# DRAM round trip of the pairwise dot products: one sample-minor layout and shared store/load helpers for every unit, plus a re-interleaved tail on the tensor engine

A Trainium2 kernel in raw Bass, reviewed for correctness before it was run.

## The reference

~~~python
import numpy as np
import jax
import jax.numpy as jnp
def _softmax(x, axis=-1):
    return jax.nn.softmax(x, axis=axis)
def _gelu(x):
    return jax.nn.gelu(x, approximate=True)
def _silu(x):
    return jax.nn.silu(x)
def _sigmoid(x):
    return jax.nn.sigmoid(x)
def _layernorm(x, axis=-1, eps=1e-05):
    m = jnp.mean(x, axis=axis, keepdims=True)
    v = jnp.var(x, axis=axis, keepdims=True)
    return (x - m) / jnp.sqrt(v + eps)
def _scatter_add(tgt, idx, src, axis=0):
    return tgt.at[idx].add(src)
def _segment_sum(src, seg, n):
    return jax.ops.segment_sum(src, seg, n)
kernel_name = 'mk_dlrm_tower_d1_rec_r8_31a26a'
def setup_inputs(seed: int=0):
    np.random.seed(seed)
    _w = jnp.asarray
    def _rec_inputs():
        import jax
        import jax.numpy as jnp
        _tk = jax.random.key(seed)
        ids = jnp.stack([jax.random.randint(jax.random.fold_in(_tk, 200 + f), (2048,), 0, v, jnp.int32) for f, v in enumerate([12500, 12500, 1000, 1250, 12500, 12500, 1000, 1000, 1250, 12500, 1000, 125000, 12500, 12500, 1250, 12500, 1000, 12500, 1250, 1000, 1000, 1000, 1000, 1000, 1000, 1000])], axis=1)
        tbl_0 = 0.05 * jax.random.normal(jax.random.fold_in(_tk, 500 + 0), (12500, 128), jnp.float32)
        tbl_1 = 0.05 * jax.random.normal(jax.random.fold_in(_tk, 500 + 1), (12500, 128), jnp.float32)
        tbl_2 = 0.05 * jax.random.normal(jax.random.fold_in(_tk, 500 + 2), (1000, 128), jnp.float32)
        tbl_3 = 0.05 * jax.random.normal(jax.random.fold_in(_tk, 500 + 3), (1250, 128), jnp.float32)
        tbl_4 = 0.05 * jax.random.normal(jax.random.fold_in(_tk, 500 + 4), (12500, 128), jnp.float32)
        tbl_5 = 0.05 * jax.random.normal(jax.random.fold_in(_tk, 500 + 5), (12500, 128), jnp.float32)
        tbl_6 = 0.05 * jax.random.normal(jax.random.fold_in(_tk, 500 + 6), (1000, 128), jnp.float32)
        tbl_7 = 0.05 * jax.random.normal(jax.random.fold_in(_tk, 500 + 7), (1000, 128), jnp.float32)
        tbl_8 = 0.05 * jax.random.normal(jax.random.fold_in(_tk, 500 + 8), (1250, 128), jnp.float32)
        tbl_9 = 0.05 * jax.random.normal(jax.random.fold_in(_tk, 500 + 9), (12500, 128), jnp.float32)
        tbl_10 = 0.05 * jax.random.normal(jax.random.fold_in(_tk, 500 + 10), (1000, 128), jnp.float32)
        tbl_11 = 0.05 * jax.random.normal(jax.random.fold_in(_tk, 500 + 11), (125000, 128), jnp.float32)
        tbl_12 = 0.05 * jax.random.normal(jax.random.fold_in(_tk, 500 + 12), (12500, 128), jnp.float32)
        tbl_13 = 0.05 * jax.random.normal(jax.random.fold_in(_tk, 500 + 13), (12500, 128), jnp.float32)
        tbl_14 = 0.05 * jax.random.normal(jax.random.fold_in(_tk, 500 + 14), (1250, 128), jnp.float32)
        tbl_15 = 0.05 * jax.random.normal(jax.random.fold_in(_tk, 500 + 15), (12500, 128), jnp.float32)
        tbl_16 = 0.05 * jax.random.normal(jax.random.fold_in(_tk, 500 + 16), (1000, 128), jnp.float32)
        tbl_17 = 0.05 * jax.random.normal(jax.random.fold_in(_tk, 500 + 17), (12500, 128), jnp.float32)
        tbl_18 = 0.05 * jax.random.normal(jax.random.fold_in(_tk, 500 + 18), (1250, 128), jnp.float32)
        tbl_19 = 0.05 * jax.random.normal(jax.random.fold_in(_tk, 500 + 19), (1000, 128), jnp.float32)
        tbl_20 = 0.05 * jax.random.normal(jax.random.fold_in(_tk, 500 + 20), (1000, 128), jnp.float32)
        tbl_21 = 0.05 * jax.random.normal(jax.random.fold_in(_tk, 500 + 21), (1000, 128), jnp.float32)
        tbl_22 = 0.05 * jax.random.normal(jax.random.fold_in(_tk, 500 + 22), (1000, 128), jnp.float32)
        tbl_23 = 0.05 * jax.random.normal(jax.random.fold_in(_tk, 500 + 23), (1000, 128), jnp.float32)
        tbl_24 = 0.05 * jax.random.normal(jax.random.fold_in(_tk, 500 + 24), (1000, 128), jnp.float32)
        tbl_25 = 0.05 * jax.random.normal(jax.random.fold_in(_tk, 500 + 25), (1000, 128), jnp.float32)
        _rk = jax.random.fold_in(_tk, 7)
        r_dense = -0.000520686 + 1.00062 * jax.random.normal(jax.random.fold_in(_rk, 101), (2048, 128), jnp.float32)
        W_top1 = 0.0456912 * jax.random.normal(jax.random.fold_in(_tk, 801), (479, 512), jnp.float32)
        W_top2 = 0.0441942 * jax.random.normal(jax.random.fold_in(_tk, 802), (512, 256), jnp.float32)
        W_top3 = 0.0625 * jax.random.normal(jax.random.fold_in(_tk, 803), (256, 1), jnp.float32)
        b_top1 = jnp.zeros((512,), jnp.float32)
        b_top2 = jnp.zeros((256,), jnp.float32)
        return (r_dense, ids, tbl_0, tbl_1, tbl_2, tbl_3, tbl_4, tbl_5, tbl_6, tbl_7, tbl_8, tbl_9, tbl_10, tbl_11, tbl_12, tbl_13, tbl_14, tbl_15, tbl_16, tbl_17, tbl_18, tbl_19, tbl_20, tbl_21, tbl_22, tbl_23, tbl_24, tbl_25, W_top1, b_top1, W_top2, b_top2, W_top3)
    r_dense, ids, tbl_0, tbl_1, tbl_2, tbl_3, tbl_4, tbl_5, tbl_6, tbl_7, tbl_8, tbl_9, tbl_10, tbl_11, tbl_12, tbl_13, tbl_14, tbl_15, tbl_16, tbl_17, tbl_18, tbl_19, tbl_20, tbl_21, tbl_22, tbl_23, tbl_24, tbl_25, W_top1, b_top1, W_top2, b_top2, W_top3 = _rec_inputs()
    def _L0_rec_setup():
        import jax, jax.numpy as jnp
        import numpy as np
        B, NUM_EMBS, D = (2048, 26, 128)
        key = jax.random.key(seed)
        k1, k2 = jax.random.split(key)
        dense = jax.random.normal(k1, (B, D), dtype=jnp.float32)
        embs = jax.random.normal(k2, (B, NUM_EMBS, D), dtype=jnp.float32)
        return {'dense': dense, 'embs': embs}
    _L0_rec_all = _L0_rec_setup()
    _L0_rec_in = {k: v for k, v in _L0_rec_all.items() if k in ()}
    del _L0_rec_all
    return {'r_dense': r_dense, 'ids': ids, 'tbl_0': tbl_0, 'tbl_1': tbl_1, 'tbl_2': tbl_2, 'tbl_3': tbl_3, 'tbl_4': tbl_4, 'tbl_5': tbl_5, 'tbl_6': tbl_6, 'tbl_7': tbl_7, 'tbl_8': tbl_8, 'tbl_9': tbl_9, 'tbl_10': tbl_10, 'tbl_11': tbl_11, 'tbl_12': tbl_12, 'tbl_13': tbl_13, 'tbl_14': tbl_14, 'tbl_15': tbl_15, 'tbl_16': tbl_16, 'tbl_17': tbl_17, 'tbl_18': tbl_18, 'tbl_19': tbl_19, 'tbl_20': tbl_20, 'tbl_21': tbl_21, 'tbl_22': tbl_22, 'tbl_23': tbl_23, 'tbl_24': tbl_24, 'tbl_25': tbl_25, 'W_top1': W_top1, 'b_top1': b_top1, 'W_top2': W_top2, 'b_top2': b_top2, 'W_top3': W_top3}
def reference(r_dense, ids, tbl_0, tbl_1, tbl_2, tbl_3, tbl_4, tbl_5, tbl_6, tbl_7, tbl_8, tbl_9, tbl_10, tbl_11, tbl_12, tbl_13, tbl_14, tbl_15, tbl_16, tbl_17, tbl_18, tbl_19, tbl_20, tbl_21, tbl_22, tbl_23, tbl_24, tbl_25, W_top1, b_top1, W_top2, b_top2, W_top3):
    import jax
    import jax.numpy as jnp
    def _L0_rec_ref(dense, embs):
        import jax, jax.numpy as jnp
        import numpy as np
        B, NUM_EMBS, D = (2048, 26, 128)
        T = jnp.concatenate([dense[:, None, :], embs], axis=1)
        N = T.shape[1]
        Z = jnp.einsum('bnd,bmd->bnm', T, T)
        iu0, iu1 = jnp.triu_indices(N, k=1)
        return Z[:, iu0, iu1]
    e = jnp.stack([tbl_0[ids[:, 0]], tbl_1[ids[:, 1]], tbl_2[ids[:, 2]], tbl_3[ids[:, 3]], tbl_4[ids[:, 4]], tbl_5[ids[:, 5]], tbl_6[ids[:, 6]], tbl_7[ids[:, 7]], tbl_8[ids[:, 8]], tbl_9[ids[:, 9]], tbl_10[ids[:, 10]], tbl_11[ids[:, 11]], tbl_12[ids[:, 12]], tbl_13[ids[:, 13]], tbl_14[ids[:, 14]], tbl_15[ids[:, 15]], tbl_16[ids[:, 16]], tbl_17[ids[:, 17]], tbl_18[ids[:, 18]], tbl_19[ids[:, 19]], tbl_20[ids[:, 20]], tbl_21[ids[:, 21]], tbl_22[ids[:, 22]], tbl_23[ids[:, 23]], tbl_24[ids[:, 24]], tbl_25[ids[:, 25]]], axis=1)
    z = _L0_rec_ref(r_dense, e)
    z = z.reshape(z.shape[0], -1)
    h = jnp.concatenate([z, r_dense], axis=1)
    h = jnp.maximum(h @ W_top1 + b_top1, 0.0)
    h = jnp.maximum(h @ W_top2 + b_top2, 0.0)
    y = h @ W_top3
    return y
_drawn_inputs = setup_inputs
def setup_inputs(seed=0):
    import zlib
    import numpy as np
    out = dict(_drawn_inputs(seed))
    spreads = {'b_top1': (0.0, 0.1), 'b_top2': (0.0, 0.1)}
    factors = {}
    for name, (base, spread) in spreads.items():
        noise = np.random.default_rng([zlib.crc32(name.encode()), seed]).standard_normal(out[name].shape)
        drawn = base * np.exp(spread * noise) if base else spread * noise
        out[name] = jnp.asarray(drawn.astype(out[name].dtype))
    for name, factor in factors.items():
        out[name] = (out[name] * factor).astype(out[name].dtype)
    return out
~~~

## The kernel before

This version passed the check below.

~~~python
from contextlib import ExitStack
import concourse.bass as bass
from concourse import mybir
F32 = mybir.dt.float32
F32R = mybir.dt.float32r
F16 = mybir.dt.float16
I32 = mybir.dt.int32
U32 = mybir.dt.uint32
ALU = mybir.AluOpType
ACT = mybir.ActivationFunctionType
P = 128
ONEHOT = 8
RING = 4
RAWS = 4
MAX_ROUND = 4
LOW_BITS = 12
def plan(table_rows):
    nt = len(table_rows)
    least = min(table_rows)
    small = [f for f in range(nt) if table_rows[f] == least]
    onehot = sorted(small[-(ONEHOT - 1):] + small[:1])
    runs = []
    for n in range(nt + 1):
        if n - 1 in onehot:
            continue
        if runs and runs[-1][-1] == n - 1 and len(runs[-1]) < MAX_ROUND:
            runs[-1].append(n)
        else:
            runs.append([n])
    return onehot, runs
def pair_weight_pieces(nv, half, per_chunk):
    def triu(n, m):
        return n * nv - n * (n + 1) // 2 + m - n - 1
    pieces = []
    for m in range(nv - 1):
        pieces.append((triu(m, m + 1), min(half, nv - 1 - m), m // per_chunk, m % per_chunk * half, 1))
    for n in range(half):
        m = nv - half + n
        while m < nv:
            cnt = min(nv - m, per_chunk - m % per_chunk)
            pieces.append((triu(n, m), cnt, m // per_chunk, m % per_chunk * half + n + nv - m - 1, half - 1))
            m += cnt
    return pieces
def dlrm_tower(nc, r_dense, ids, tables, W1, b1, W2, b2, W3, out):
    B, NT = ids.shape
    D = r_dense.shape[1]
    F1, F2 = W1.shape[1], W2.shape[1]
    NV = NT + 1
    HALF = (NV - 1) // 2
    PAIRS = NV * HALF
    TILES = B // P
    UNITS = TILES // 2
    Q = 2 * P
    NJ, NI = 4, P // 4
    HI = NI // 2
    F1C, F2C = F1 // P, F2 // P
    PC = -(-PAIRS // P)
    MC = NV // PC
    KP = MC * HALF
    WIDE = NV + HALF
    onehot, rounds = plan([t.shape[0] for t in tables])
    NR = len(rounds)
    flat = [n for r in rounds for n in r]
    place = {n: i for i, n in enumerate(flat)}
    V = tables[onehot[0]].shape[0]
    CH = 8
    VP = V // CH
    assert VP * CH == V and VP <= P and V <= 2048 and D == P and UNITS % 2 == 0 and NR % 2 == 1
    assert NV % 2 == 1 and MC * PC == NV and KP <= P and HI * NV <= 512
    w1_pieces = pair_weight_pieces(NV, HALF, MC)
    SHUFFLED = 16 * NJ * PC
    SHUFFLED_LAST = 16 * PC
    WEIGHTS = 16 * (len(w1_pieces) + 5)
    dots = nc.dram_tensor("dots", (2, NJ, NI * WIDE * Q // NJ), F32, kind="Internal").ap()
    ids_rows = nc.dram_tensor("ids_rows", (UNITS, ONEHOT, Q), F16, kind="Internal").ap()
    dots_last = nc.dram_tensor("dots_last", (2, NV + 1, WIDE, P), F32, kind="Internal").ap()
    with ExitStack() as ctx:
        def sb(name, shape, dt):
            return ctx.enter_context(nc.sbuf_tensor(name, shape, dt))
        def psum(name, shape, dt):
            return ctx.enter_context(nc.psum_tensor(name, shape, dt))
        def sem(name):
            return ctx.enter_context(nc.semaphore(name))
        T = sb("T", [P, 2, Q, NV], F32)
        tab_hi = sb("tab_hi", [P, ONEHOT, CH, D], F32R)
        tab_lo = sb("tab_lo", [P, ONEHOT, CH, D], F32R)
        hot = sb("hot", [P, 2, CH, Q], F32R)
        rows = sb("rows", [P, 2, len(flat), D], F32)
        gram = sb("gram", [P, NV, Q // NJ], F32)
        pairs = sb("pairs", [P, 2, PC, Q], F32)
        w1 = sb("w1", [P, PC + 1, F1], F32)
        w2 = sb("w2", [P, F1C, F2], F32)
        w3 = sb("w3", [P, F2C], F32)
        bias1 = sb("bias1", [P, F1C], F32)
        bias2 = sb("bias2", [P, F2C], F32)
        h1 = sb("h1", [P, F1C, Q], F32)
        h2 = sb("h2", [P, F2C, 2, P], F32)
        y = sb("y", [P, TILES], F32)
        ids_all = sb("ids_all", [P, TILES, NT], I32)
        ids_hot = sb("ids_hot", [P, ONEHOT * (TILES - 1) + P], F32)
        ids_near = sb("ids_near", [P, 2, ONEHOT, Q], F16)
        idx = sb("idx", [P, 4, NT], I32)
        ident = sb("ident", [P, P], F32)
        minus_row = sb("minus_row", [P, 1], F32)
        stage = T[:, 1].rearrange("p q n -> p (q n)")
        raw = [stage[:VP, i * CH * D:(i + 1) * CH * D] for i in range(RAWS)]
        top = [stage[:VP, (RAWS + i) * CH * D:(RAWS + i + 1) * CH * D] for i in range(2)]
        ids_t = pairs[:].rearrange("p a c q -> p (a c q)").bitcast(F16)[0:ONEHOT, 0:UNITS * Q].rearrange(
            "p (u q) -> p u q", u=UNITS)
        gram_last = [rows[:, l].rearrange("p n d -> p (n d)")[:, 0:WIDE * NI].rearrange(
            "p (n i) -> p n i", n=WIDE) for l in range(2)]
        look_ps = psum("look_ps", [P, RING, 512], F32)
        gram_ps = psum("gram_ps", [P, 2, 512], F32)
        mlp_ps = psum("mlp_ps", [P, 2, 2, Q], F32)
        idx_landed = [sem(f"idx_landed{i}") for i in range(4)]
        dense_landed = [sem(f"dense_landed{i}") for i in range(2)]
        rows_landed = [[sem(f"rows_landed{i}_{r}") for r in range(NR)] for i in range(2)]
        ids_landed = sem("ids_landed")
        ids_rows_stored = sem("ids_rows_stored")
        ids_near_landed = [sem(f"ids_near_landed{i}") for i in range(2)]
        raw_landed = [sem(f"raw_landed{i}") for i in range(RAWS)]
        weights_landed = sem("weights_landed")
        dots_stored = sem("dots_stored")
        shuffled = [sem(f"shuffled{i}") for i in range(2)]
        dots_last_stored = [sem(f"dots_last_stored{l}") for l in range(2)]
        shuffled_last = [sem(f"shuffled_last{l}") for l in range(2)]
        stored = sem("stored")
        tiles_begun = sem("tiles_begun")
        ident_zero = sem("ident_zero")
        ident_ready = sem("ident_ready")
        minus_row_ready = sem("minus_row_ready")
        ids_relative = sem("ids_relative")
        ids_hot_ready = sem("ids_hot_ready")
        ids_turned = sem("ids_turned")
        ids_t_ready = sem("ids_t_ready")
        top_ready = sem("top_ready")
        hi_ready = sem("hi_ready")
        lo_ready = sem("lo_ready")
        hot_ready = sem("hot_ready")
        hot_looked = sem("hot_looked")
        turned = sem("turned")
        look_free = sem("look_free")
        gram_done = sem("gram_done")
        gram_free = sem("gram_free")
        l1_done = sem("l1_done")
        h1_ready = sem("h1_ready")
        l2_done = sem("l2_done")
        h2_ready = sem("h2_ready")
        l3_done = sem("l3_done")
        y_ready = sem("y_ready")
        ids_v = ids.rearrange("(p t) f -> p t f", p=P)
        dense_v = r_dense.rearrange("(p t) d -> p t d", p=P)
        T_tile = [[T[:, par].rearrange("p (j l i) n -> p l n j i", j=NJ, l=2)[:, l] for l in range(2)]
                  for par in range(2)]
        QJ = Q // NJ
        def tile_of(it, a, l):
            return 4 * it + 2 * a + l
        def ids_bank(u):
            banks = [mlp_ps[:, 0].rearrange("p f q -> p (f q)"), mlp_ps[:, 1].rearrange("p f q -> p (f q)"),
                     look_ps[:, 0], look_ps[:, 1]]
            return banks[u // 2][:, u % 2 * Q:(u % 2 + 1) * Q]
        turns = [[("turn", l, r) for r in range(NR)] for l in range(2)]
        looks = [("look", k) for k in range(ONEHOT)]
        EARLY = ONEHOT // 2
        START = looks[:EARLY] + turns[0] + looks[EARLY:]
        SECOND = [turns[1][0], looks[NR], turns[1][1], turns[1][2], *looks[NR + 1:ONEHOT - 1], *turns[1][3:],
                  looks[ONEHOT - 1]]
        FIRST = turns[1] + looks
        ORDER = [key for r in range(NR) for key in (turns[0][r], looks[r])] + SECOND
        LAST = turns[0] + turns[1]
        assert len(START) + len(FIRST) == ONEHOT + len(ORDER) and 2 * len(ORDER) % RING == 0 and ONEHOT % 2 == 0
        def use_of(it, a, key, order):
            if order is START:
                return START.index(key)
            if order is FIRST:
                return len(START) + FIRST.index(key)
            return ONEHOT + len(ORDER) * (2 * it + a) + order.index(key)
        def bank_of(a, key, order):
            return use_of(0, a, key, order) % RING
        def last_l1(l, f):
            bank = (mlp_ps[:, f // 2].rearrange("p f q -> p (f q)") if l == 1 else look_ps[:, f // 2])
            return bank[:, f % 2 * P:(f % 2 + 1) * P]
        def last_l2(l, f):
            return look_ps[:, 2 + l, f * P:(f + 1) * P]
        def last_l3(l):
            return look_ps[:, l, 0:1]
        block = ctx.enter_context(nc.Block())
        @block.sync
        def _(sp):
            def load_idx(it, a, l):
                t, s = tile_of(it, a, l), (2 * a + l) % 4
                sp.dma_start(idx[:, s, :], ids_v[:, bass.ds(t, 1), :].rearrange("p a f -> p (a f)")
                             ).then_inc(idx_landed[s], 16)
            def load_dense(it, a, l):
                t = tile_of(it, a, l)
                sp.dma_start(rows[:, l, place[0], :], dense_v[:, bass.ds(t, 1), :].rearrange("p a d -> p (a d)")
                             ).then_inc(dense_landed[l], 16)
            def load_raw(k):
                if k >= RAWS:
                    sp.wait_ge(lo_ready, k - RAWS + 1)
                sp.dma_start(raw[k % RAWS], tables[onehot[k]].rearrange("(p c) d -> p (c d)", c=CH)
                             ).then_inc(raw_landed[k % RAWS], 16)
            def load_weights():
                for w_row, cnt, c, r, step in w1_pieces:
                    sp.dma_start(w1[r:r + step * (cnt - 1) + 1:step, c, :], W1[w_row:w_row + cnt, :]
                                 ).then_inc(weights_landed, 16)
                sp.dma_start(w1[:, PC, :], W1[PAIRS:PAIRS + D, :]).then_inc(weights_landed, 16)
                sp.dma_start(w2[:], W2.rearrange("(c p) f -> p c f", p=P)).then_inc(weights_landed, 16)
                with nc.allow_non_contiguous_dma(reason="a few hundred words"):
                    sp.dma_start(w3[:], W3.rearrange("(c p) o -> p (c o)", p=P)).then_inc(weights_landed, 16)
                    sp.dma_start(bias1[:], b1.rearrange("(c p) -> p c", p=P)).then_inc(weights_landed, 16)
                    sp.dma_start(bias2[:], b2.rearrange("(c p) -> p c", p=P)).then_inc(weights_landed, 16)
            def load_ids_near(it, a):
                sp.dma_start(ids_near[:, a % 2], ids_rows[bass.ds(2 * it + a, 1)].rearrange("u k q -> u (k q)")
                             .to_broadcast([P, ONEHOT * Q])).then_inc(ids_near_landed[a % 2], 16)
            def unit(it, a, last=False, weights=False, ids_ahead=True):
                if not last:
                    load_idx(it, a + 1, 0)
                for l in range(2):
                    if not last:
                        sp.wait_ge(turned, 2 * NR + NR * (tile_of(it, a, l) + 1))
                        load_dense(it, a + 1, l)
                        if l == 0:
                            load_idx(it, a + 1, 1)
                    if l == 0 and ids_ahead:
                        sp.wait_ge(hot_ready, ONEHOT * (2 * it + a + 1))
                        load_ids_near(it, a + 2)
                    if l == 0 and weights:
                        load_weights()
                if last:
                    for l in range(2):
                        shuffle_last(l)
                    return
                sp.wait_ge(gram_free, 2 + 4 * (2 * it + a + 1))
                rows_v = dots[a % 2].rearrange("j (m n i) -> (j m) n i", m=NI, n=WIDE)
                sp.dma_start(rows_v[:, 0:NV, :], gram[:]).then_inc(dots_stored, 16)
                sp.dma_start(rows_v[:, NV:WIDE, :], gram[:, 0:HALF]).then_inc(dots_stored, 16)
                sp.wait_ge(dots_stored, 32 * (2 * it + a + 1))
                for c in range(PC):
                    first, step = MC * c * WIDE + MC * c + 1, WIDE + 1
                    for j in range(NJ):
                        src = dots[a % 2, j, first * QJ:(first + MC * step) * QJ].rearrange("(m x) -> m x", m=MC)
                        sp.dma_start(pairs[0:KP, a % 2, c, j * QJ:(j + 1) * QJ],
                                     src[:, 0:HALF * QJ].rearrange("m (k i) -> m k i", i=QJ)
                                     ).then_inc(shuffled[a % 2], 16)
            def shuffle_last(l):
                sp.wait_ge(gram_free, 2 + 2 * (TILES - 1 + l))
                dst = dots_last[l, 0:NV].rearrange("m n (j i) -> j m n i", j=NJ)
                for j in range(NJ):
                    sp.dma_start(dst[j], gram_last[l][32 * j:32 * j + NV]).then_inc(dots_last_stored[l], 16)
                sp.wait_ge(dots_last_stored[l], 16 * NJ)
                flat_dots = dots_last[l].rearrange("m n s -> (m n s)")
                for c in range(PC):
                    first, step = MC * c * WIDE + MC * c + 1, WIDE + 1
                    src = flat_dots[first * P:(first + MC * step) * P].rearrange("(m x) -> m x", m=MC)
                    sp.dma_start(pairs[0:KP, 1, c, l * P:(l + 1) * P],
                                 src[:, 0:HALF * P].rearrange("m (k s) -> m k s", s=P)
                                 ).then_inc(shuffled_last[l], 16)
            load_idx(0, 0, 0)
            sp.dma_start(ids_all[:], ids_v).then_inc(ids_landed, 16)
            for k in range(RAWS):
                load_raw(k)
            load_idx(0, 0, 1)
            sp.wait_ge(ids_t_ready, UNITS)
            sp.dma_start(ids_rows.rearrange("u k q -> k u q"), ids_t).then_inc(ids_rows_stored, 16)
            load_raw(RAWS)
            load_raw(RAWS + 1)
            sp.wait_ge(ids_rows_stored, 16)
            load_ids_near(0, 0)
            for k in range(RAWS + 2, ONEHOT):
                load_raw(k)
            load_dense(0, 0, 0)
            load_dense(0, 0, 1)
            load_ids_near(0, 1)
            unit(0, 0, weights=True)
            unit(0, 1)
            with sp.Fori(1, UNITS // 2 - 1) as it:
                unit(it, 0)
                unit(it, 1)
            unit(UNITS // 2 - 1, 0, ids_ahead=False)
            unit(UNITS // 2 - 1, 1, last=True, ids_ahead=False)
            sp.wait_ge(y_ready, UNITS + 1)
            sp.dma_start(out.rearrange("(p t) o -> p (t o)", p=P), y[:]).then_inc(stored, 16)
            sp.wait_ge(stored, 16)
        @block.gpsimd
        def _(pool):
            nc.gpsimd.memset(ident[:], 0.0).then_inc(ident_zero, 1)
            pool.wait_ge(ident_zero, 1)
            nc.gpsimd.affine_select(out=ident[:], in_=ident[:], compare_op=ALU.not_equal, fill=1.0, base=0,
                                    pattern=[[-1, P]], channel_multiplier=1).then_inc(ident_ready, 1)
            nc.gpsimd.iota(minus_row[:], pattern=[[0, 1]], base=0, channel_multiplier=-CH,
                           allow_small_or_imprecise_dtypes=True).then_inc(minus_row_ready, 1)
            def gather(it, a, l):
                t, s = tile_of(it, a, l), (2 * a + l) % 4
                pool.wait_ge(idx_landed[s], 16 * (it + (2 * a + l) // 4 + 1))
                pool.wait_ge(turned, NR * (t + 1))
                pool.sem_inc(tiles_begun, 1)
                for r in range(NR):
                    for n in rounds[r]:
                        if n == 0:
                            continue
                        pool.indirect_dma_start(
                            rows[:, l, place[n], :], None, tables[n - 1],
                            bass.IndirectOffsetOnAxis(ap=idx[:, s, n - 1:n].bitcast(U32), axis=0),
                        ).then_inc(rows_landed[l][r], 16)
            with pool.Fori(0, UNITS // 2) as it:
                for a in range(2):
                    for l in range(2):
                        gather(it, a, l)
        @block.vector
        def _(dve):
            nc.vector.memset(ids_hot[:, ONEHOT * TILES:], 0.0).then_inc(ids_hot_ready, 1)
            dve.wait_ge(ids_landed, 16)
            ids_hot_v = ids_hot[:, 0:ONEHOT * TILES].rearrange("p (t k) -> p t k", k=ONEHOT)
            nc.vector.tensor_copy(ids_hot_v[:, :, 0:1], ids_all[:, :, onehot[0]:onehot[0] + 1]).then_inc(ids_hot_ready, 1)
            nc.vector.tensor_copy(ids_hot_v[:, :, 1:], ids_all[:, :, onehot[1]:onehot[-1] + 1]).then_inc(ids_hot_ready, 1)
            for h in range(2):
                nc.vector.memset(gram_ps[:, h, :], 0.0).then_inc(gram_free, 1)
            def split(k):
                dve.wait_ge(raw_landed[k % RAWS], 16 * (k // RAWS + 1))
                if k >= 2:
                    dve.wait_ge(hi_ready, k - 1)
                nc.vector.tensor_scalar(top[k % 2].bitcast(I32), raw[k % RAWS].bitcast(I32), -(1 << LOW_BITS), None,
                                        ALU.bitwise_and).then_inc(top_ready, 1)
                dve.wait_ge(top_ready, k + 1)
                nc.vector.tensor_tensor(tab_lo[:VP, k].rearrange("p c d -> p (c d)"), raw[k % RAWS], top[k % 2],
                                        ALU.subtract).then_inc(lo_ready, 1)
            def compare(it, a, k):
                g = ONEHOT * (2 * it + a) + k
                dve.wait_ge(ids_relative, g + 1)
                if not (isinstance(g, int) and g < 2):
                    dve.wait_ge(hot_looked, g - 1)
                for c in range(CH):
                    eq = nc.vector.tensor_scalar(hot[:VP, k % 2, c], ids_near[:VP, a % 2, k], float(c), None,
                                                 ALU.is_equal)
                eq.then_inc(hot_ready, 1)
            def gram_out(it, a, l):
                if l == 0 and not (isinstance(it, int) and (it, a) == (0, 0)):
                    dve.wait_ge(dots_stored, 32 * (2 * it + a))
                for h in range(2):
                    dve.wait_ge(gram_done, 2 * tile_of(it, a, l) + h + 1)
                    i0 = l * NI + h * HI
                    nc.vector.tensor_copy(
                        gram[:, :, i0:i0 + HI],
                        gram_ps[:, h, 0:HI * NV].rearrange("p (i n) -> p n i", n=NV)).then_inc(gram_free, 1)
            def gram_last_out(l):
                for h in range(2):
                    dve.wait_ge(gram_done, 2 * (TILES - 2 + l) + h + 1)
                    dots_v = gram_ps[:, h, 0:HI * NV].rearrange("p (i n) -> p n i", n=NV)
                    nc.vector.tensor_copy(gram_last[l][:, 0:NV, h * HI:(h + 1) * HI], dots_v)
                    nc.vector.tensor_copy(gram_last[l][:, NV:WIDE, h * HI:(h + 1) * HI], dots_v[:, 0:HALF]
                                          ).then_inc(gram_free, 1)
            def unit(it, a, ahead=True):
                for k in range(2, NR + 2):
                    compare(it, a + 1, k)
                gram_out(it, a, 0)
                for k in range(NR + 2, ONEHOT):
                    compare(it, a + 1, k)
                if ahead:
                    compare(it, a + 2, 0)
                gram_out(it, a, 1)
                if ahead:
                    compare(it, a + 2, 1)
            for k in range(RAWS):
                split(k)
            for k in range(ONEHOT):
                if k + RAWS < ONEHOT:
                    split(k + RAWS)
                compare(0, 0, k)
            compare(0, 1, 0)
            compare(0, 1, 1)
            gram_out(0, 0, 0)
            compare(0, 1, 2)
            gram_out(0, 0, 1)
            for k in range(3, ONEHOT):
                compare(0, 1, k)
            compare(0, 2, 0)
            compare(0, 2, 1)
            unit(0, 1)
            with dve.Fori(1, UNITS // 2 - 1) as it:
                unit(it, 0)
                unit(it, 1)
            unit(UNITS // 2 - 1, 0, ahead=False)
            for l in range(2):
                gram_last_out(l)
        @block.scalar
        def _(act):
            nc.scalar.nop().then_inc(look_free, RING)
            ids_t_v = ids_t.rearrange("p u (j l i) -> p u l j i", j=NJ, l=2)
            for u in range(UNITS):
                act.wait_ge(ids_turned, u // 2 + 1)
                nc.scalar.copy(ids_t_v[:, u], ids_bank(u)[0:ONEHOT].rearrange("p (l j i) -> p l j i", l=2, j=NJ)
                               ).then_inc(ids_t_ready, 1)
            def hi_out(k):
                act.wait_ge(top_ready, k + 1)
                nc.scalar.copy(tab_hi[:VP, k].rearrange("p c d -> p (c d)"), top[k % 2]).then_inc(hi_ready, 1)
            def make_relative(it, a, first, end):
                act.wait_ge(ids_near_landed[a % 2], 16 * (it + a // 2 + 1))
                nc.scalar.activation(ids_near[:VP, a % 2, first:end], ids_near[:VP, a % 2, first:end], ACT.Identity,
                                     bias=minus_row[:VP]).then_inc(ids_relative, end - first)
            def hot_out(it, a, k, order, user=0):
                act.wait_ge(hot_looked, ONEHOT * (2 * it + a) + k + 1)
                nc.scalar.copy(T[:, a % 2, :, onehot[k] + 1], look_ps[:, bank_of(user, ("look", k), order), 0:Q]
                               ).then_inc(look_free, 1)
            def turn_out(it, a, l, first_round, end_round, order):
                for r in range(first_round, end_round):
                    n, cnt = rounds[r][0], len(rounds[r])
                    act.wait_ge(turned, 2 * NR + NR * tile_of(it, a, l) + r + 1)
                    nc.scalar.copy(T_tile[a % 2][l][:, n:n + cnt],
                                   look_ps[:, bank_of(a, ("turn", l, r), order), 0:cnt * P].rearrange(
                                       "p (n j i) -> p n j i", n=cnt, j=NJ)).then_inc(look_free, 1)
            def h1_out(it, a, half):
                act.wait_ge(weights_landed, WEIGHTS)
                act.wait_ge(l1_done, 2 * (2 * it + a) + half + 1)
                for f in range(half * F1C // 2, (half + 1) * F1C // 2):
                    nc.scalar.activation(h1[:, f], mlp_ps[:, half, f % 2], ACT.Relu, bias=bias1[:, f:f + 1]
                                         ).then_inc(h1_ready, 1)
            def h2_out(it, a):
                act.wait_ge(l2_done, 2 * it + a + 1)
                for f in range(F2C):
                    nc.scalar.activation(h2[:, f].rearrange("p l (j i) -> p j l i", j=NJ),
                                         mlp_ps[:, 0, f].rearrange("p (j l i) -> p j l i", j=NJ, l=2),
                                         ACT.Relu, bias=bias2[:, f:f + 1]
                                         ).then_inc(h2_ready, 1)
            def y_out(it, a):
                act.wait_ge(l3_done, 2 * it + a + 1)
                nc.scalar.copy(y[:, bass.ds(tile_of(it, a, 0), 2)], mlp_ps[:, 1, 0, 0:2]).then_inc(y_ready, 1)
            def unit(it, a, layer2=True, ahead=True):
                for r in range(NR):
                    turn_out(it, a, 0, r, r + 1, ORDER)
                    if layer2 and r == NR - 2:
                        h2_out(it, a - 2)
                    if layer2 and r == NR - 1:
                        y_out(it, a - 2)
                    hot_out(it, a + 1, r, ORDER, a)
                turn_out(it, a, 1, 0, 1, ORDER)
                hot_out(it, a + 1, NR, ORDER, a)
                if ahead:
                    make_relative(it, a + 2, 0, ONEHOT // 2)
                turn_out(it, a, 1, 1, 3, ORDER)
                if ahead:
                    make_relative(it, a + 2, ONEHOT // 2, ONEHOT)
                h1_out(it, a - 1, 0)
                for k in range(NR + 1, ONEHOT - 1):
                    hot_out(it, a + 1, k, ORDER, a)
                turn_out(it, a, 1, 3, NR, ORDER)
                h1_out(it, a - 1, 1)
                hot_out(it, a + 1, ONEHOT - 1, ORDER, a)
            for k in range(RAWS):
                hi_out(k)
            act.wait_ge(minus_row_ready, 1)
            make_relative(0, 0, 0, 1)
            hi_out(RAWS)
            make_relative(0, 0, 1, ONEHOT)
            for k in range(ONEHOT):
                if k > 0 and k + RAWS < ONEHOT:
                    hi_out(k + RAWS)
                if k == EARLY:
                    turn_out(0, 0, 0, 0, NR, START)
                hot_out(0, 0, k, START)
                if k == EARLY:
                    make_relative(0, 1, 0, ONEHOT)
            turn_out(0, 0, 1, 0, NR, FIRST)
            for k in range(ONEHOT):
                hot_out(0, 1, k, FIRST)
                if k == NR:
                    make_relative(0, 2, 0, ONEHOT)
            unit(0, 1, layer2=False)
            with act.Fori(1, UNITS // 2 - 1) as it:
                unit(it, 0)
                unit(it, 1)
            end = UNITS // 2 - 1
            unit(end, 0, ahead=False)
            def last_h1_out(l):
                for half in range(2):
                    act.wait_ge(l1_done, 2 * (UNITS - 1) + 2 * l + half + 1)
                    for f in range(half * F1C // 2, (half + 1) * F1C // 2):
                        nc.scalar.activation(h1[:, f, l * P:(l + 1) * P], last_l1(l, f), ACT.Relu,
                                             bias=bias1[:, f:f + 1]).then_inc(h1_ready, 1)
            def last_h2_out(l):
                act.wait_ge(l2_done, UNITS + l)
                for f in range(F2C):
                    nc.scalar.activation(h2[:, f, l], last_l2(l, f), ACT.Relu, bias=bias2[:, f:f + 1]
                                         ).then_inc(h2_ready, 1)
            def last_y_out(l):
                act.wait_ge(l3_done, UNITS + l)
                nc.scalar.copy(y[:, TILES - 2 + l:TILES - 1 + l], last_l3(l)).then_inc(y_ready, 1)
            turn_out(end, 1, 0, 0, NR - 1, LAST)
            h2_out(end, -1)
            turn_out(end, 1, 0, NR - 1, NR, LAST)
            y_out(end, -1)
            h1_out(end, 0, 0)
            h1_out(end, 0, 1)
            turn_out(end, 1, 1, 0, NR, LAST)
            h2_out(end, 0)
            last_h1_out(0)
            y_out(end, 0)
            last_h2_out(0)
            last_h1_out(1)
            last_y_out(0)
            last_h2_out(1)
            last_y_out(1)
        @block.tensor
        def _(pe):
            nc.tensor.nop().then_inc(turned, 2 * NR)
            def lookup(it, a, k, order, users):
                pe.wait_ge(hot_ready, ONEHOT * (2 * it + a) + k + 1)
                if order is START:
                    pe.wait_ge(hi_ready, k + 1)
                    pe.wait_ge(lo_ready, k + 1)
                pe.wait_ge(look_free, use_of(*users, ("look", k), order) + 1)
                for c in range(CH):
                    for half, w in enumerate((tab_hi, tab_lo)):
                        mm = pe.matmul(look_ps[:, bank_of(users[1], ("look", k), order), 0:Q], w[:VP, k, c], hot[:VP, k % 2, c],
                                       start=(c == 0 and half == 0), stop=(c == CH - 1 and half == 1))
                mm.then_inc(hot_looked, 1)
            def turn(it, a, l, first_round, end_round, order):
                use = 2 * it + a + 1
                for r in range(first_round, end_round):
                    if 0 in rounds[r]:
                        pe.wait_ge(dense_landed[l], 16 * use)
                    pe.wait_ge(rows_landed[l][r], 16 * (len(rounds[r]) - (0 in rounds[r])) * use)
                    pe.wait_ge(look_free, use_of(it, a, ("turn", l, r), order) + 1)
                    bank = bank_of(a, ("turn", l, r), order)
                    for i, n in enumerate(rounds[r]):
                        mm = pe.transpose(look_ps[:, bank, i * P:(i + 1) * P], rows[:, l, place[n], :], ident[:])
                    mm.then_inc(turned, 1)
            def products(it, a, l, last_use, order):
                t = tile_of(it, a, l)
                pe.wait_ge(look_free, RING + use_of(it, a, last_use, order) + 1)
                for h in range(2):
                    pe.wait_ge(gram_free, 2 * t + h + 1)
                    for i in range(HI):
                        for j in range(NJ):
                            q = (j * 2 + l) * NI + h * HI + i
                            mm = pe.matmul(gram_ps[32 * j:32 * j + NV, h, i * NV:(i + 1) * NV],
                                           T[:, a % 2, q, :], T[:, a % 2, q, 0:NV], start=True, stop=True)
                    mm.then_inc(gram_done, 1)
            def layer1(it, a, first, end):
                for i in range(first, end):
                    f, c = i // (PC + 1), i % (PC + 1)
                    if i == 0:
                        pe.wait_ge(weights_landed, WEIGHTS)
                        pe.wait_ge(shuffled[a % 2], SHUFFLED * (it + a // 2 + 1))
                    kk = P if c == PC else KP
                    rhs = T[:, a % 2, :, 0] if c == PC else pairs[:kk, a % 2, c]
                    mm = pe.matmul(mlp_ps[:, f * 2 // F1C, f % 2], w1[:kk, c, f * P:(f + 1) * P], rhs,
                                   start=(c == 0), stop=(c == PC))
                    if c == PC and f % 2 == 1:
                        mm.then_inc(l1_done, 1)
            def layer2(it, a, first, end):
                for i in range(first, end):
                    f, c = i // F1C, i % F1C
                    if i == 0:
                        pe.wait_ge(h1_ready, F1C * (2 * it + a + 1))
                    mm = pe.matmul(mlp_ps[:, 0, f], w2[:, c, f * P:(f + 1) * P], h1[:, c],
                                   start=(c == 0), stop=(c == F1C - 1))
                    if i == F2C * F1C - 1:
                        mm.then_inc(l2_done, 1)
            def layer3(it, a):
                pe.wait_ge(h2_ready, F2C * (2 * it + a + 1))
                for l in range(2):
                    for c in range(F2C):
                        mm = pe.matmul(mlp_ps[:, 1, 0, l:l + 1], h2[:, c, l], w3[:, c:c + 1],
                                       start=(c == 0), stop=(c == F2C - 1))
                mm.then_inc(l3_done, 1)
            def unit(it, a, mlp2=True):
                for r in range(NR):
                    turn(it, a, 0, r, r + 1, ORDER)
                    if mlp2 and r < NR - 1:
                        layer2(it, a - 2, L2_CUT[r], L2_CUT[r + 1])
                    if mlp2 and r == NR - 1:
                        layer3(it, a - 2)
                    lookup(it, a + 1, r, ORDER, (it, a))
                products(it, a, 0, turns[0][-1], ORDER)
                for r in range(NR):
                    turn(it, a, 1, r, r + 1, ORDER)
                    layer1(it, a - 1, L1_CUT[r], L1_CUT[r + 1])
                    if r == 0:
                        lookup(it, a + 1, NR, ORDER, (it, a))
                    if r == 2:
                        for k in range(NR + 1, ONEHOT - 1):
                            lookup(it, a + 1, k, ORDER, (it, a))
                products(it, a, 1, turns[1][-1], ORDER)
                lookup(it, a + 1, ONEHOT - 1, ORDER, (it, a))
            L2_CUT = [r * F2C * F1C // (NR - 1) for r in range(NR)]
            L1_CUT = [r * F1C * (PC + 1) // NR for r in range(NR + 1)]
            pe.wait_ge(ident_ready, 1)
            pe.wait_ge(ids_hot_ready, 3)
            for t in range(TILES):
                mm = pe.transpose(ids_bank(t // 2)[:, (t % 2) * P:(t % 2 + 1) * P],
                                  ids_hot[:, t * ONEHOT:t * ONEHOT + P], ident[:])
                if t % 4 == 3:
                    mm.then_inc(ids_turned, 1)
            pe.wait_ge(ids_t_ready, UNITS)
            for k in range(ONEHOT):
                if k == EARLY:
                    turn(0, 0, 0, 0, NR, START)
                lookup(0, 0, k, START, (0, 0))
            turn(0, 0, 1, 0, NR, FIRST)
            for k in range(ONEHOT):
                lookup(0, 1, k, FIRST, (0, 0))
                if k == 0:
                    products(0, 0, 0, START[-1], START)
                if k == 1:
                    products(0, 0, 1, turns[1][-1], FIRST)
            unit(0, 1, mlp2=False)
            with pe.Fori(1, UNITS // 2 - 1) as it:
                unit(it, 0)
                unit(it, 1)
            end = UNITS // 2 - 1
            unit(end, 0)
            def last_layer1(l):
                pe.wait_ge(shuffled_last[l], SHUFFLED_LAST)
                dense = T[:, 1].rearrange("p (j l i) n -> p l j i n", j=NJ, l=2)[:, l, :, :, 0]
                for f in range(F1C):
                    for c in range(PC + 1):
                        kk = P if c == PC else KP
                        mm = pe.matmul(last_l1(l, f), w1[:kk, c, f * P:(f + 1) * P],
                                       dense if c == PC else pairs[:kk, 1, c, l * P:(l + 1) * P],
                                       start=(c == 0), stop=(c == PC))
                    if f % 2 == 1:
                        mm.then_inc(l1_done, 1)
            def last_layer2(l):
                for f in range(F2C):
                    for c in range(F1C):
                        if f == 0:
                            pe.wait_ge(h1_ready, F1C * (UNITS - 1 + l) + c + 1)
                        mm = pe.matmul(last_l2(l, f), w2[:, c, f * P:(f + 1) * P], h1[:, c, l * P:(l + 1) * P],
                                       start=(c == 0), stop=(c == F1C - 1))
                mm.then_inc(l2_done, 1)
            def last_layer3(l):
                pe.wait_ge(h2_ready, F2C * (UNITS + l))
                for c in range(F2C):
                    mm = pe.matmul(last_l3(l), h2[:, c, l], w3[:, c:c + 1], start=(c == 0), stop=(c == F2C - 1))
                mm.then_inc(l3_done, 1)
            for r in range(NR - 1):
                turn(end, 1, 0, r, r + 1, LAST)
                layer2(end, -1, L2_CUT[r], L2_CUT[r + 1])
            turn(end, 1, 0, NR - 1, NR, LAST)
            layer3(end, -1)
            products(end, 1, 0, turns[0][-1], LAST)
            layer1(end, 0, 0, F1C * (PC + 1) // 2)
            pe.wait_ge(y_ready, UNITS - 2)
            layer1(end, 0, F1C * (PC + 1) // 2, F1C * (PC + 1))
            turn(end, 1, 1, 0, NR, LAST)
            layer2(end, 0, 0, F1C)
            products(end, 1, 1, turns[1][-1], LAST)
            layer2(end, 0, F1C, F2C * F1C)
            last_layer1(0)
            layer3(end, 0)
            last_layer2(0)
            pe.wait_ge(y_ready, UNITS - 1)
            last_layer1(1)
            last_layer3(0)
            last_layer2(1)
            last_layer3(1)
_INS = ['r_dense', 'ids'] + [f'tbl_{i}' for i in range(26)] + ['W_top1', 'b_top1', 'W_top2', 'b_top2', 'W_top3']
def kernel(**inputs):
    import numpy as _np
    import concourse.bacc as _bacc
    from concourse import mybir as _mybir
    from concourse.bass_utils import run_bass_kernel_spmd as _run
    nc = _bacc.Bacc("TRN2", target_bir_lowering=False, num_devices=1)
    arrays, args = {}, []
    for name in _INS:
        a = _np.ascontiguousarray(inputs[name])
        arrays[f"in_{name}_dram"] = a
        args.append(nc.dram_tensor(f"in_{name}_dram", a.shape, _mybir.dt.from_np(a.dtype), kind="ExternalInput").ap())
    out = nc.dram_tensor("out_0_dram", (inputs['r_dense'].shape[0], 1), _mybir.dt.float32, kind="ExternalOutput").ap()
    dlrm_tower(nc, args[0], args[1], args[2:28], *args[28:33], out)
    r = _run(nc, [arrays], core_ids=[0])
    return r.results[0]["out_0_dram"]
~~~

## The change

The ordinary units now shuffle their dot products as the last unit already did. The vector engine writes the wrapped copy of the first `HALF` columns into a wider `gram`. Four stores, one per 32-partition group, put the samples in order in `dots`, and one load per chunk fills `pairs` in place of four.
Shared helpers `store_dots`, `load_pairs` and `copy_dots` replace the two separate code paths, so a unit issues 7 DMAs instead of 14. At the end of the tensor engine's program, parts of layer 2 are placed between the last transposes and the last products, to cover the scalar engine's copies.

~~~diff
--- before.py
+++ after.py
@@ -67,12 +67,12 @@
     VP = V // CH
     assert VP * CH == V and VP <= P and V <= 2048 and D == P and UNITS % 2 == 0 and NR % 2 == 1
     assert NV % 2 == 1 and MC * PC == NV and KP <= P and HI * NV <= 512
     w1_pieces = pair_weight_pieces(NV, HALF, MC)
-    SHUFFLED = 16 * NJ * PC
-    SHUFFLED_LAST = 16 * PC
+    STORED = 16 * NJ
+    SHUFFLED = 16 * PC
     WEIGHTS = 16 * (len(w1_pieces) + 5)
-    dots = nc.dram_tensor("dots", (2, NJ, NI * WIDE * Q // NJ), F32, kind="Internal").ap()
+    dots = nc.dram_tensor("dots", (2, NV + 1, WIDE, Q), F32, kind="Internal").ap()
     ids_rows = nc.dram_tensor("ids_rows", (UNITS, ONEHOT, Q), F16, kind="Internal").ap()
     dots_last = nc.dram_tensor("dots_last", (2, NV + 1, WIDE, P), F32, kind="Internal").ap()
     with ExitStack() as ctx:
         def sb(name, shape, dt):
@@ -85,9 +85,9 @@
         tab_hi = sb("tab_hi", [P, ONEHOT, CH, D], F32R)
         tab_lo = sb("tab_lo", [P, ONEHOT, CH, D], F32R)
         hot = sb("hot", [P, 2, CH, Q], F32R)
         rows = sb("rows", [P, 2, len(flat), D], F32)
-        gram = sb("gram", [P, NV, Q // NJ], F32)
+        gram = sb("gram", [P, WIDE, Q // NJ], F32)
         pairs = sb("pairs", [P, 2, PC, Q], F32)
         w1 = sb("w1", [P, PC + 1, F1], F32)
         w2 = sb("w2", [P, F1C, F2], F32)
         w3 = sb("w3", [P, F2C], F32)
@@ -231,32 +231,28 @@
                     for l in range(2):
                         shuffle_last(l)
                     return
                 sp.wait_ge(gram_free, 2 + 4 * (2 * it + a + 1))
-                rows_v = dots[a % 2].rearrange("j (m n i) -> (j m) n i", m=NI, n=WIDE)
-                sp.dma_start(rows_v[:, 0:NV, :], gram[:]).then_inc(dots_stored, 16)
-                sp.dma_start(rows_v[:, NV:WIDE, :], gram[:, 0:HALF]).then_inc(dots_stored, 16)
-                sp.wait_ge(dots_stored, 32 * (2 * it + a + 1))
+                store_dots(gram, dots[a % 2], dots_stored)
+                sp.wait_ge(dots_stored, STORED * (2 * it + a + 1))
                 for c in range(PC):
-                    first, step = MC * c * WIDE + MC * c + 1, WIDE + 1
-                    for j in range(NJ):
-                        src = dots[a % 2, j, first * QJ:(first + MC * step) * QJ].rearrange("(m x) -> m x", m=MC)
-                        sp.dma_start(pairs[0:KP, a % 2, c, j * QJ:(j + 1) * QJ],
-                                     src[:, 0:HALF * QJ].rearrange("m (k i) -> m k i", i=QJ)
-                                     ).then_inc(shuffled[a % 2], 16)
+                    load_pairs(dots[a % 2], c, pairs[0:KP, a % 2, c], shuffled[a % 2])
+            def store_dots(rows_sb, rows_dram, stored_sem):
+                dst = rows_dram[0:NV].rearrange("m n (j i) -> j m n i", j=NJ)
+                for j in range(NJ):
+                    sp.dma_start(dst[j], rows_sb[32 * j:32 * j + NV]).then_inc(stored_sem, 16)
+            def load_pairs(rows_dram, c, dst, landed_sem):
+                samples = rows_dram.shape[2]
+                first, step = MC * c * (WIDE + 1) + 1, WIDE + 1
+                src = rows_dram.rearrange("m n s -> (m n s)")[first * samples:(first + MC * step) * samples]
+                src = src.rearrange("(m x) -> m x", m=MC)[:, 0:HALF * samples]
+                sp.dma_start(dst, src.rearrange("m (k s) -> m k s", k=HALF)).then_inc(landed_sem, 16)
             def shuffle_last(l):
                 sp.wait_ge(gram_free, 2 + 2 * (TILES - 1 + l))
-                dst = dots_last[l, 0:NV].rearrange("m n (j i) -> j m n i", j=NJ)
-                for j in range(NJ):
-                    sp.dma_start(dst[j], gram_last[l][32 * j:32 * j + NV]).then_inc(dots_last_stored[l], 16)
-                sp.wait_ge(dots_last_stored[l], 16 * NJ)
-                flat_dots = dots_last[l].rearrange("m n s -> (m n s)")
+                store_dots(gram_last[l], dots_last[l], dots_last_stored[l])
+                sp.wait_ge(dots_last_stored[l], STORED)
                 for c in range(PC):
-                    first, step = MC * c * WIDE + MC * c + 1, WIDE + 1
-                    src = flat_dots[first * P:(first + MC * step) * P].rearrange("(m x) -> m x", m=MC)
-                    sp.dma_start(pairs[0:KP, 1, c, l * P:(l + 1) * P],
-                                 src[:, 0:HALF * P].rearrange("m (k s) -> m k s", s=P)
-                                 ).then_inc(shuffled_last[l], 16)
+                    load_pairs(dots_last[l], c, pairs[0:KP, 1, c, l * P:(l + 1) * P], shuffled_last[l])
             load_idx(0, 0, 0)
             sp.dma_start(ids_all[:], ids_v).then_inc(ids_landed, 16)
             for k in range(RAWS):
                 load_raw(k)
@@ -333,24 +329,22 @@
                 for c in range(CH):
                     eq = nc.vector.tensor_scalar(hot[:VP, k % 2, c], ids_near[:VP, a % 2, k], float(c), None,
                                                  ALU.is_equal)
                 eq.then_inc(hot_ready, 1)
+            def copy_dots(dst, h):
+                dots_v = gram_ps[:, h, 0:HI * NV].rearrange("p (i n) -> p n i", n=NV)
+                nc.vector.tensor_copy(dst[:, 0:NV, h * HI:(h + 1) * HI], dots_v)
+                nc.vector.tensor_copy(dst[:, NV:WIDE, h * HI:(h + 1) * HI], dots_v[:, 0:HALF]).then_inc(gram_free, 1)
             def gram_out(it, a, l):
                 if l == 0 and not (isinstance(it, int) and (it, a) == (0, 0)):
-                    dve.wait_ge(dots_stored, 32 * (2 * it + a))
+                    dve.wait_ge(dots_stored, STORED * (2 * it + a))
                 for h in range(2):
                     dve.wait_ge(gram_done, 2 * tile_of(it, a, l) + h + 1)
-                    i0 = l * NI + h * HI
-                    nc.vector.tensor_copy(
-                        gram[:, :, i0:i0 + HI],
-                        gram_ps[:, h, 0:HI * NV].rearrange("p (i n) -> p n i", n=NV)).then_inc(gram_free, 1)
+                    copy_dots(gram[:, :, l * NI:(l + 1) * NI], h)
             def gram_last_out(l):
                 for h in range(2):
                     dve.wait_ge(gram_done, 2 * (TILES - 2 + l) + h + 1)
-                    dots_v = gram_ps[:, h, 0:HI * NV].rearrange("p (i n) -> p n i", n=NV)
-                    nc.vector.tensor_copy(gram_last[l][:, 0:NV, h * HI:(h + 1) * HI], dots_v)
-                    nc.vector.tensor_copy(gram_last[l][:, NV:WIDE, h * HI:(h + 1) * HI], dots_v[:, 0:HALF]
-                                          ).then_inc(gram_free, 1)
+                    copy_dots(gram_last[l], h)
             def unit(it, a, ahead=True):
                 for k in range(2, NR + 2):
                     compare(it, a + 1, k)
                 gram_out(it, a, 0)
@@ -610,9 +604,9 @@
                 unit(it, 1)
             end = UNITS // 2 - 1
             unit(end, 0)
             def last_layer1(l):
-                pe.wait_ge(shuffled_last[l], SHUFFLED_LAST)
+                pe.wait_ge(shuffled_last[l], SHUFFLED)
                 dense = T[:, 1].rearrange("p (j l i) n -> p l j i n", j=NJ, l=2)[:, l, :, :, 0]
                 for f in range(F1C):
                     for c in range(PC + 1):
                         kk = P if c == PC else KP
@@ -642,12 +636,14 @@
             products(end, 1, 0, turns[0][-1], LAST)
             layer1(end, 0, 0, F1C * (PC + 1) // 2)
             pe.wait_ge(y_ready, UNITS - 2)
             layer1(end, 0, F1C * (PC + 1) // 2, F1C * (PC + 1))
-            turn(end, 1, 1, 0, NR, LAST)
+            turn(end, 1, 1, 0, NR - 1, LAST)
             layer2(end, 0, 0, F1C)
+            turn(end, 1, 1, NR - 1, NR, LAST)
+            layer2(end, 0, F1C, F1C + 2)
             products(end, 1, 1, turns[1][-1], LAST)
-            layer2(end, 0, F1C, F2C * F1C)
+            layer2(end, 0, F1C + 2, F2C * F1C)
             last_layer1(0)
             layer3(end, 0)
             last_layer2(0)
             pe.wait_ge(y_ready, UNITS - 1)
~~~

## The check

The check is the build for the chip, then a run in the instruction-level simulator with its race detector on. The run must end, and the outputs must be finite and agree with the reference within bounds. The ways it can end:

A. it passes
B. a data race: two accesses to the same memory (SBUF, PSUM or DRAM) that nothing orders, a PSUM bank conflict among them
C. a semaphore race: a wait that different increments can meet, or an increment or clear that is not ordered with a wait and can change what the wait sees
D. deadlock or hang: instructions wait on each other for ever, whether the build finds the cycle, the simulator stops, or the run times out
E. NaN or inf turns up in an output or on the way
F. wrong values: finite, but they differ from the reference by more than the check allows
G. a read of memory that was never written or still holds another tile's data, or an access out of bounds
H. the build refuses the kernel: no space, an operand or instruction that the hardware rules do not allow, or a check of the builder such as low-precision accumulation
I. the chip stops the program with an error

## The review, before the run

Sizes: NV=27, HALF=13, WIDE=40, NJ=4, QJ=64, Q=256, MC=9, PC=3, KP=117, UNITS=8, NR=5, and 19 gathered or dense vectors in `flat`.

**Layout.** `products` uses q = (j·2+l)·32 + h·16 + i. `copy_dots(gram[:, :, l * NI:(l + 1) * NI], h)` puts that dot at partition 32j+m, inner index l·32+h·16+i. `"m n (j i) -> j m n i"` stores it at sample j·64+l·32+h·16+i, which is q. The dense operand `T[:, a % 2, :, 0]` is in q order too, so the layer 1 columns agree.

**Bounds and unwritten DRAM.** `load_pairs` starts at 9c·41+1. For c=2 the slice is 739 to 1108 in units of `samples`, inside 28·40=1120. The elements read for row m are 41m+1 to 41m+13. For m=26 that is 1067 to 1079, below 27·40=1080, so the unwritten row 27 is never read. Columns 27 to 39 are filled by the second copy in `copy_dots`.

**Shapes.** The load pairs `[117,256]` with `[9,13,256]`. The old loads paired `[117,64]` and `[117,128]` with the same kind of source, so this form already built and ran. `dots[a % 2]` has a Python `a`, and both helpers are defined before any `unit` call.

**`dots_stored`.** Four stores of 16 give 64 per unit. SP waits for `STORED * (2 * it + a + 1)` and DVE for `STORED * (2 * it + a)`. Unit u's stores are issued only after `gram_free` reaches 2+4(u+1), which follows DVE's wait, so no later store can satisfy an earlier wait.

**`shuffled`.** Three loads give 48 per unit, and PE waits for `SHUFFLED * (it + a // 2 + 1)`. With a=-1 this becomes slot 1 and `it` units, which is right. Same-parity loads of unit u+2 follow `gram_free` of u+2, hence PE's `layer1(u)`. That also protects `dots[a % 2]` and `pairs` against overwrite. `last_layer1` now uses the same 48.

**`gram_free`.** There is still one increment per half, now on the second of two copies. The old `gram_last_out` had this form, and both PE's rewrite of `gram_ps` and SP's DMA relied on it. The copies run in order on one engine, so the second increment covers the first.

**`gram` reuse.** DVE rewrites it only after all four stores of the previous unit. Partitions 27 to 31 of each quadrant come from the zeroed `gram_ps`, and the stores skip them.

**SBUF.** `gram` grows from 6912 to 10240 bytes. The total rises from about 200,036 to 203,364 bytes per partition. The Trainium skill's SBUF page gives about 208 KiB usable, that is 212,992 bytes, so it fits with about 9 KB to spare.

**Tail order.** This deserves the least trust. PE now runs turns 0 to 3, layer 2 for f=0, turn 4, two steps of f=1, the products, then the other two steps.
- Deadlock: `layer2(end, 0, 0, F1C)` needs only `h1_ready`. ACT issues both `h1_out(end, 0, …)` calls before `turn_out(end, 1, 1, …)`, so they never wait on the postponed turn. That turn needs look slots which ACT frees from turns already issued.
- Open accumulation: f=1 starts after f=0 has closed. Between its steps PE writes only `gram_ps`, and `look_ps` was written before it began. `mlp_ps[:, 0]` is a different bank, so no start flag clears its bits. `L2_CUT` already splits a group the same way.
- Counts: the ranges 0–4, 4–6 and 6–8 cover all eight steps once, and `l2_done` fires at step 7.
- Aliasing: `gram_last[1]` overlays `rows[:, 1]`. DVE writes it only after `gram_done` from products issued behind turn 4. The products' `look_free` wait still precedes `last_layer1(0)` reusing `look_ps`.

**Descriptors.** Each store makes 1080 runs of 256 bytes, far below the per-engine limit. The last unit already had that count.

**Numerics.** The dot operands and accumulation order are unchanged, and the two halves of layer 2 sum in the same sequence.

Chances: A 93%, B 2%, C 1%, D 1%, E 0.5%, F 1%, G 0.5%, H 0.9%, I 0.1%.
Forecast: A.

## The result

The version passed the check.

## Which parts matter

Each of these was run through the same check:

- the change without its part at lines 235 to 258 (from `rows_v = dots[a % 2].rearrange("j (m n i) -> (j m) n i", m=NI, n=WIDE)`) of the kernel before: was refused by the build ("ValueError: Input dims and shape must have the same length. input_dims = [["j"], ["m", "n", "i"]], input_shape = [28, 40, 256] /   line 671, in kernel: dlrm_tower(nc, args[0], args[1], args[2:28], *args[28:33], out) /   line 188, in dlrm_tower: @block.sync")

## Why

**DRAM layout.** `dots` is now `(2, NV + 1, WIDE, Q)`, that is 28 × 40 × 256 words per slot. `store_dots` writes group `j` through `"m n (j i) -> j m n i"`, so a dot lands at sample j·64 + l·32 + h·16 + i. That equals `q = (j * 2 + l) * NI + h * HI + i` in `products`, so each column of `pairs` and the same column of the dense operand `T[:, a % 2, :, 0]` in layer 1 name the same sample. If `gram`'s inner index had put h outside l, the numbers would be finite and wrong (not run).

**Wrapped columns.** `load_pairs` reads positions 41m+1 to 41m+13 for vector m. The highest is 1079 at m=26, inside the 27·40 = 1080 positions that are stored. Columns 27 to 39 now come from the second copy in `copy_dots`, which is why `gram` needs `WIDE` columns. The larger `gram` brings the declared SBUF tensors to 203,364 bytes per partition in sum, and the build accepted it.

**Declaration and users go together.** With the SP part at lines 235 to 258 left out, the build refused the kernel: the old `rearrange("j (m n i) -> (j m) n i", ...)` expects two dimensions and met `[28, 40, 256]`. That run confirms the new shape and that the old indexing cannot survive it. It ends before any semaphore or value is exercised.

**Store count.** Four stores of 16 make 64 per unit. `STORED` is 64 in both SP's wait `STORED * (2 * it + a + 1)` and DVE's `STORED * (2 * it + a)`. Had 32 stayed, half the increments would have met SP's first wait, and the loads could have read `dots` before all the stores landed (not run).

**Load count.** Three loads make 48 per unit, and PE waits for `SHUFFLED * (it + a // 2 + 1)`. Had the old 192 stayed, PE's first `layer1` would have waited for 192 while unit 0 brings 48. The later loads into that slot need products that come behind that wait in PE's code, so the kernel would have hung (not run).

**Reuse of `gram`, `dots` and `pairs`.** DVE overwrites `gram` only after the previous unit's four stores. SP's stores and loads of unit u+2 follow `gram_free` of that unit. Those products come after PE's `layer1` of unit u, which had waited for unit u's loads and read them.

**`gram_free`.** It still rises once per half, on the second copy. Had it sat on the first, PE could have rewritten `gram_ps` and SP could have stored `gram` under the second copy (not run).

**Tail.** `turn(end, 1, 1, NR - 1, NR, LAST)` is use 8 + 18·7 + 9 = 143 and waits for `look_free` ≥ 144. With the initial 4, that needs uses 0 to 139 copied out, and use 139 is the turn of round 0, l=1. In PE's code that turn comes before `layer2(end, 0, 0, F1C)`. ACT reaches its copy right after both `h1_out(end, 0, ...)` calls, whose `layer1` also comes earlier on PE. ACT first waits for the `l2_done` of this layer 2 in the later `h2_out(end, 0)`, so no cycle forms.

The ranges 0–4, 4–6 and 6–8 cover layer 2 once. f=0 and f=1 share the bank `mlp_ps[:, 0]`, but f=0 is finished before f=1 starts. Between the parts of f=1 PE writes only `gram_ps`. Another starting group in `mlp_ps[:, 0]` there would have cleared f=1's written-bits, and lost its partial sum, in the quadrants it writes (not run).

**Not settled.** No run isolates the tail, the `gram` widening or the counts. Nothing shows whether either half of the change is faster.

## On a chip

`gram_free` rides only on the second copy of each pair, so SP relies on the first copy's writes to `gram`, and PE on its reads of `gram_ps`, being done by then. The Trainium skill's VectorE page (DVE Perf Modes) warns that its DRAIN is no data-visibility fence but measures no case of this form, so the simulator pass leaves it open. The speed is open too: the stores now move 256-byte runs where the old code allowed runs of thousands of bytes, and the skill's DMA page (Bandwidth & Descriptors) puts line rate at 512 bytes or more.

## The review in hindsight

The forecast of A was right. The steps that carried it were the layout proof (store sample index equal to q), the bound 1079 < 1080, and the counts 64 and 48 checked against the waits on `dots_stored`, `shuffled` and `shuffled_last`. The wait on `dots_last_stored`, which also uses `STORED`, was not named; its value of 64 did not change.

The tail was given the least trust, but its deadlock argument stayed in words: "That turn needs look slots which ACT frees from turns already issued". `use_of` gives the number: use 143 waits for 144, which means the copy of use 139.

For the postponed turn the aliasing worry also had a shorter answer. `gram_last` covers words 0 to 1279 of `rows[:, l]`, while the postponed round holds places 15 to 18, words 1920 to 2431, so the two never overlap. Places 0 to 9 do lie under `gram_last` and still need the order that the review gave.

"The copies run in order on one engine, so the second increment covers the first" was assumed rather than shown. It rested on the old `gram_last_out`, which had passed in the same form.

## What to carry to other kernels

When the number of DMAs per trip changes, recount the increments and check every wait on that semaphore, on all engines. When a scratch tensor's layout changes, prove the writer's index equal to the reader's as formulas, and bound the last element read by the last one written. When work is interleaved into a matmul accumulation group, check that nothing in between starts a group in the same PSUM bank: the Trainium skill's PSUM page says a starting matmul clears the written-bits of the whole bank in the quadrants it writes.
